# A change to a kernel

A Trainium2 kernel in Tile for eight cores. Each change is traced through the code before it is run; then its result is given, and at the end why.

## The inputs

From the reference program:

~~~python
kernel_name = 'mk_early_fusion_d2_tok_img256_r4_f450c7'
~~~

The reference program's inputs, by name, type and shape, before any split over the cores:

~~~text
x: bfloat16 [8, 64, 128, 64]
txt: bfloat16 [8, 32, 64]
L0_tok_W: bfloat16 [64, 1152]
L0_attn_w_qkv: bfloat16 [64, 192]
L0_attn_b_qkv: bfloat16 [192]
L0_attn_w_out: bfloat16 [64, 64]
L0_attn_b_out: bfloat16 [64]
L0_ffn_gate_w: bfloat16 [64, 16]
L0_ffn_gate_b: bfloat16 [16]
L0_ffn_w1: bfloat16 [16, 64, 128]
L0_ffn_b1: bfloat16 [16, 128]
L0_ffn_w2: bfloat16 [16, 128, 64]
L0_ffn_b2: bfloat16 [16, 64]
L0_ffn_gamma: bfloat16 [64]
L0_ffn_beta: bfloat16 [64]
L1_attn_E: bfloat16 [64, 256]
L1_attn_Dx: bfloat16 [256, 64]
L1_attn_Dy: bfloat16 [256, 64]
L1_ffn_Wg: bfloat16 [8, 64]
L1_ffn_bg: bfloat16 [8]
L1_ffn_W1: bfloat16 [8, 256, 64]
L1_ffn_b1: bfloat16 [8, 256]
L1_ffn_W2: bfloat16 [8, 64, 256]
L1_ffn_b2: bfloat16 [8, 64]
~~~

## The kernel

This version passes the check below.

~~~python
import numpy as np
import ml_dtypes
from concourse import mybir
import concourse.bass as bass
F32 = mybir.dt.float32
BF16 = mybir.dt.bfloat16
ACT = mybir.ActivationFunctionType
ALU = mybir.AluOpType
EPS = 1e-5
T = 1056
NT = 9
SAFE = 87.5
def input_shard_spec():
    b8 = (("core_a", "core_b", "hbm"), None, None)
    return {"x": b8 + (None,), "txt": b8}
def kernel(tc, ins, outs):
    nc = tc.nc
    out = outs[0]
    bfnp = ml_dtypes.bfloat16
    t = np.arange(16)[None, :]
    f = np.arange(9)[:, None]
    dft = np.concatenate([np.cos(2 * np.pi * t * f / 16) / 4, -np.sin(2 * np.pi * t * f / 16) / 4], 0)
    hi = dft.astype(bfnp).astype(np.float32)
    lo = (dft - hi)
    dft2 = np.concatenate([hi, lo], 0)
    dft2 = dft2.reshape(36, 2, 2, 4).transpose(0, 2, 1, 3).reshape(36, 16).astype(bfnp)
    s_ = np.arange(128)[:, None]
    tau = np.arange(256)[None, :]
    m0 = np.where(tau > s_, 0.97 ** (np.maximum(tau - 1 - s_, 0).astype(np.float64)), 0.0).astype(bfnp)
    c_dft = nc.inline_tensor(np.ascontiguousarray(dft2), name="c_dft")
    c_mask = nc.inline_tensor(np.ascontiguousarray(m0), name="c_mask")
    dct = np.broadcast_to(0.97 ** np.arange(256, dtype=np.float64), (128, 256)).astype(bfnp)
    dcs = (0.97 ** (255 - np.arange(256, dtype=np.float64))).reshape(2, 128).T.astype(np.float32)
    c_dct = nc.inline_tensor(np.ascontiguousarray(dct), name="c_dct")
    c_dcs = nc.inline_tensor(np.ascontiguousarray(dcs), name="c_dcs")
    c_idf = nc.inline_tensor(np.eye(128, dtype=np.float32), name="c_idf")
    c_idb = nc.inline_tensor(np.eye(128).astype(bfnp), name="c_idb")
    c_cen = nc.inline_tensor((np.eye(64) - 1.0 / 64).astype(bfnp), name="c_cen")
    from contextlib import ExitStack
    with ExitStack() as es:
        cp = es.enter_context(tc.tile_pool(name="const", bufs=1))
        wp = es.enter_context(tc.tile_pool(name="work", bufs=2))
        pp = es.enter_context(tc.tile_pool(name="pexp", bufs=3))
        ps = es.enter_context(tc.tile_pool(name="ps", bufs=2, space=bass.MemoryType.PSUM))
        dp = es.enter_context(tc.tile_pool(name="dram", bufs=1, space=bass.MemoryType.DRAM))
        def wk(shape, dt=F32):
            tag = "wk"
            if tail_mode[0]:
                wk_ctr[0] += 1
                tag = ("wk", "sc", "wk", "sc", "wk", "O")[wk_ctr[0] % 6]
            n = {"wk": 3, "sc": 2, "O": 1}[tag]
            p = ps.tile(shape, dt, tag=tag, name=tag, bufs=n)
            used = slots[tag]
            if cur[0] and len(used) >= n:
                cur[0].t = max(cur[0].t, touch.get(used[-n], 0.0) + LAT)
                cur[0].eng = None
            used.append(p[:].tensor.name)
            return p
        tail_mode = [False]
        wk_ctr = [0]
        slots = {"wk": [], "sc": [], "O": []}
        touch = {}
        cur = [None]
        def scp(shape=(128, 2, 512), dt=F32):
            return ps.tile(list(shape), dt, tag="sc", name="sc", bufs=2)
        nc.scalar.preload_act_table_set("natural_log_exp_and_others")
        x = ins["x"]
        wl = cp.tile([36, 64, 64], BF16, name="wl")
        wsrc = ins["L0_tok_W"].rearrange("o (r c) -> r o c", c=64)
        nc.sync.dma_start(out=wl[0:18], in_=wsrc)
        nc.scalar.dma_start(out=wl[18:36], in_=wsrc)
        dftt = cp.tile([36, 16], BF16, name="dftt")
        nc.gpsimd.dma_start(out=dftt[:], in_=c_dft[:, :])
        X = cp.tile([128, 17, 4, 64], BF16, name="X")
        xs = x[0].rearrange("c (s tp j) v -> tp c s (j v)", tp=2, j=4)
        for q in range(2):
            for tp in range(2):
                eng = nc.sync if tp == 0 else nc.scalar
                eng.dma_start(out=X[tp * 64:(tp + 1) * 64, q * 8:(q + 1) * 8].rearrange("p s j v -> p s (j v)"), in_=xs[tp, :, q * 8:(q + 1) * 8])
        for tp in range(2):
            nc.gpsimd.dma_start(out=X[tp * 64:(tp + 1) * 64, 16], in_=x[0, :, 127:128, :].to_broadcast([64, 4, 64]))
        idf = cp.tile([128, 128], F32, name="idf")
        nc.gpsimd.dma_start(out=idf[:], in_=c_idf[:, :])
        idb = cp.tile([128, 128], BF16, name="idb")
        nc.sync.dma_start(out=idb[:], in_=c_idb[:, :])
        wqkv = cp.tile([65, 192], BF16, name="wqkv")
        nc.sync.dma_start(out=wqkv[0:64], in_=ins["L0_attn_w_qkv"][:, :])
        nc.sync.dma_start(out=wqkv[64:65], in_=ins["L0_attn_b_qkv"][None, :])
        txb = cp.tile([32, 64], BF16, name="txb")
        nc.sync.dma_start(out=txb[:], in_=ins["txt"][0])
        wo = cp.tile([65, 64], BF16, name="wo")
        nc.sync.dma_start(out=wo[0:64], in_=ins["L0_attn_w_out"][:, :])
        nc.sync.dma_start(out=wo[64:65], in_=ins["L0_attn_b_out"][None, :])
        gw0 = cp.tile([65, 16], BF16, name="gw0")
        nc.sync.dma_start(out=gw0[0:64], in_=ins["L0_ffn_gate_w"][:, :])
        nc.sync.dma_start(out=gw0[64:65], in_=ins["L0_ffn_gate_b"][None, :])
        w1a = cp.tile([128, 16, 128], BF16, name="w1a")
        nc.vector.memset(w1a[64:128], 0.0)
        nc.gpsimd.dma_start(out=w1a[0:64], in_=ins["L0_ffn_w1"].rearrange("e h f -> h e f"))
        nc.gpsimd.dma_start(out=w1a[64:65], in_=ins["L0_ffn_b1"][None, :, :])
        w2a = cp.tile([128, 16, 64], BF16, name="w2a")
        nc.gpsimd.dma_start(out=w2a[:], in_=ins["L0_ffn_w2"].rearrange("e f h -> f e h"))
        b2a = cp.tile([16, 64], BF16, name="b2a")
        nc.sync.dma_start(out=b2a[:], in_=ins["L0_ffn_b2"][:, :])
        gb = cp.tile([128, 2, 64], BF16, name="gb")
        nc.sync.dma_start(out=gb[:, 0], in_=ins["L0_ffn_gamma"][:].partition_broadcast(128))
        nc.sync.dma_start(out=gb[:, 1], in_=ins["L0_ffn_beta"][:].partition_broadcast(128))
        Er = cp.tile([64, 256], BF16, name="Er")
        nc.sync.dma_start(out=Er[:], in_=ins["L1_attn_E"][:, :])
        cen = cp.tile([64, 64], BF16, name="cen")
        nc.sync.dma_start(out=cen[:], in_=c_cen[:, :])
        Dr = cp.tile([128, 4, 64], BF16, name="Dr")
        nc.gpsimd.dma_start(out=Dr[:, 0:2], in_=ins["L1_attn_Dx"].rearrange("(k p) d -> p k d", p=128))
        nc.gpsimd.dma_start(out=Dr[:, 2:4], in_=ins["L1_attn_Dy"].rearrange("(k p) d -> p k d", p=128))
        mask = cp.tile([128, 256], BF16, name="mask")
        nc.sync.dma_start(out=mask[:], in_=c_mask[:, :])
        dct = cp.tile([128, 256], BF16, name="dct")
        nc.sync.dma_start(out=dct[:], in_=c_dct[:, :])
        dcs = cp.tile([128, 2], F32, name="dcs")
        nc.sync.dma_start(out=dcs[:], in_=c_dcs[:, :])
        wgr = cp.tile([8, 64], BF16, name="wgr")
        nc.sync.dma_start(out=wgr[:], in_=ins["L1_ffn_Wg"][:, :])
        gw1 = cp.tile([65, 8], BF16, name="gw1")
        nc.sync.dma_start(out=gw1[64:65], in_=ins["L1_ffn_bg"][None, :])
        W1r = cp.tile([128, 16, 64], BF16, name="W1r")
        nc.gpsimd.dma_start(out=W1r[:], in_=ins["L1_ffn_W1"].rearrange("e (k p) d -> p (e k) d", p=128))
        W2r = cp.tile([64, 8, 256], BF16, name="W2r")
        nc.gpsimd.dma_start(out=W2r[:], in_=ins["L1_ffn_W2"].rearrange("e d h -> d e h"))
        w1b = cp.tile([128, 16, 128], BF16, name="w1b")
        nc.vector.memset(w1b[64:128], 0.0)
        nc.sync.dma_start(out=w1b[64:65], in_=ins["L1_ffn_b1"].rearrange("e (k p) -> (e k) p", p=128)[None, :, :])
        b2b = cp.tile([8, 64], BF16, name="b2b")
        nc.sync.dma_start(out=b2b[:], in_=ins["L1_ffn_b2"][:, :])
        epst = cp.tile([128, 4], F32, name="epst")
        nc.vector.memset(epst[:, 0:1], EPS)
        nc.vector.memset(epst[:, 1:2], EPS * EPS)
        onesb = cp.tile([128, 128], BF16, name="onesb")
        nc.vector.memset(onesb[:], 1.0)
        o64 = cp.tile([64, 1], BF16, name="o64")
        nc.vector.memset(o64[:], 1.0 / 64)
        epsr = cp.tile([128, 256], F32, name="epsr")
        nc.gpsimd.memset(epsr[:], 1e-12)
        x1T = cp.tile([104, T], BF16, name="x1T")
        nc.vector.memset(x1T[64:104], 0.0)
        nc.vector.memset(x1T[64:65], 1.0)
        qM = [cp.tile([128, 2, 4, 256], BF16, name="qM%d" % i) for i in range(2)]
        for i in range(2):
            nc.vector.memset(qM[i][:], 0.0)
        negh = cp.tile([128, NT], F32, name="negh")
        nc.vector.memset(negh[:], -0.5)
        ring = [cp.tile([128, 256], BF16, name="ring%d" % i) for i in range(6)]
        for r_ in ring:
            nc.gpsimd.memset(r_[64:128], 0.0)
            nc.gpsimd.memset(r_[64:65], 1.0)
        rings = list(ring)
        pw = wk([128, 64, 8])
        for o in range(64):
            for tp in range(2):
                nc.tensor.matmul(pw[tp * 64:(tp + 1) * 64, o, :], lhsT=wl[:, o, :], rhs=dftt[:, tp * 8:(tp + 1) * 8], start=True, stop=True, skip_group_check=True)
        weff = cp.tile([128, 8, 64], BF16, name="weff")
        pwv = pw[:].rearrange("p o k -> p k o")
        nc.vector.tensor_copy(weff[:, 0:4], pwv[:, 0:4])
        nc.scalar.copy(weff[:, 4:8], pwv[:, 4:8])
        h = cp.tile([128, NT, 64], F32, name="h")
        emb = cp.tile([128, 32, 16], F32, name="emb")
        for vh in range(2):
            pe = wk([128, 16, 16])
            for k in range(8):
                s, jj = k // 4, k % 4
                for g in range(2):
                    v0 = g * 32 + vh * 16
                    nc.tensor.matmul(pe[g * 64:(g + 1) * 64], lhsT=weff[:, k, :], rhs=X[:, s:s + 16, jj, v0:v0 + 16], start=(k == 0), stop=(k == 7), skip_group_check=True)
            (nc.scalar.copy if vh else nc.vector.tensor_copy)(emb[:, vh * 16:(vh + 1) * 16].rearrange("p v n -> p n v"), pe[:])
        pes = [scp([128, 4, 64]) for g in range(2)]
        for g in range(2):
            for r in range(4):
                nc.tensor.transpose(pes[g][:, r], emb[g * 64:(g + 1) * 64, r * 8:(r + 1) * 8, :].rearrange("p v n -> p (v n)"), idf[g * 64:(g + 1) * 64, g * 64:(g + 1) * 64])
        nc.vector.memset(h[:, 8], 0.0)
        nc.vector.tensor_copy(h[0:32, 8], txb[:])
        wqp = cp.tile([104, 2, 2, 4, 32], BF16, name="wqp")
        nc.vector.memset(wqp[:], 0.0)
        nc.vector.memset(wqp[64:65, 1, :, :, 8:9], 1.0)
        nc.vector.tensor_copy(wqp[96:104, 0, :, :, 8], idb[96:104, 96:104].rearrange("p (h g) -> p h g", h=2))
        for a in range(2):
            nc.vector.tensor_copy(wqp[0:65, a, :, :, 0:8], wqkv[:, a * 64:(a + 1) * 64].rearrange("p (h g d) -> p h g d", h=2, g=4))
        vA = cp.tile([128, 8, 8, 9], BF16, name="vA")
        nc.gpsimd.memset(vA[:], 1.0)
        vX = cp.tile([128, 2, 4, 9], BF16, name="vX")
        nc.gpsimd.memset(vX[:], 0.0)
        kX = cp.tile([128, 2, 128], BF16, name="kX")
        nc.gpsimd.memset(kX[:], 0.0)
        for g in range(4):
            nc.gpsimd.memset(vX[32 * g:32 * g + 32, :, g, 8:9], 1.0)
        wsq = cp.tile([65, 128], BF16, name="wsq")
        nc.vector.tensor_tensor(wsq[:], wqkv[:, 0:128], wqkv[:, 0:128], ALU.mult)
        pb = wk([1, 128])
        nc.tensor.matmul(pb[:], lhsT=onesb[0:65, 0:1], rhs=wsq[:], start=True, stop=True)
        fb = cp.tile([1, 18], F32, name="fb")
        nc.vector.tensor_reduce(out=fb[:, 0:16], in_=pb[:].rearrange("p (h d) -> p h d", d=8), axis=mybir.AxisListType.X, op=ALU.add)
        nc.vector.tensor_tensor(fb[:, 0:8], fb[:, 0:8], fb[:, 8:16], ALU.mult)
        nc.vector.tensor_reduce(out=fb[:, 16:17], in_=fb[:, 0:8], axis=mybir.AxisListType.X, op=ALU.max)
        flag = cp.tile([1, 1], mybir.dt.int32, name="flag")
        nc.vector.tensor_scalar(flag[:], fb[:, 16:17], SAFE, None, ALU.is_gt)
        fv = nc.values_load(flag[0:1, 0:1], engines=(mybir.EngineType.PE, mybir.EngineType.DVE), min_val=0, max_val=1)
        def rsq(dst, src, bias):
            P = src.shape[0]
            nc.scalar.activation(dst, src, ACT.Ln, bias=bias[0:P])
            nc.scalar.activation(dst, dst, ACT.Exp, scale=-0.5)
        def rsq_pool(dst, src, eps):
            P, n = src.shape[0], src.shape[1]
            nc.gpsimd.tensor_scalar(dst, src, eps, 1.0, ALU.add, ALU.mult)
            nc.gpsimd.tensor_tensor(dst, dst, negh[0:P, 0:n], ALU.pow)
        def stats(src, P, nt, nm):
            st = wp.tile([128, NT, 6], F32, name="st" + nm)
            mv = wp.tile([128, NT, 2], F32, name="mv" + nm, bufs=4)
            for i in range(nt):
                nc.vector.bn_stats(st[0:P, i], src[0:P, i])
                nc.vector.bn_aggr(mv[0:P, i], st[0:P, i])
            return mv
        def ln(src, P, nt, nm, act=False, dt=BF16):
            mv = stats(src, P, nt, nm)
            r = wp.tile([128, NT], F32, name="r" + nm, bufs=4)
            if act:
                rsq(r[0:P, 0:nt], mv[0:P, 0:nt, 1], epst[:, 0:1])
            else:
                rsq_pool(r[0:P, 0:nt], mv[0:P, 0:nt, 1], EPS)
            o = wp.tile([128, NT, 64], dt, name="ln" + nm)
            for i in range(nt):
                (nc.vector if act or i == 0 else nc.gpsimd).tensor_scalar(o[0:P, i], src[0:P, i], mv[0:P, i, 0:1], r[0:P, i:i + 1], ALU.subtract, ALU.mult)
            return o, mv, r
        def to_T(src, P, nt, dst, D=64, eng=None):
            for i0 in range(0, nt, 4):
                n = min(4, nt - i0)
                p = wk([128, 1024], BF16)
                for i in range(n):
                    nc.tensor.transpose(p[0:D, i * P:(i + 1) * P], src[0:P, i0 + i], idb[0:P, 0:P])
                (eng or nc.vector.tensor_copy)(dst[:, i0 * P:(i0 + n) * P], p[0:D, 0:n * P])
        x1 = cp.tile([128, NT, 64], BF16, name="x1")
        rr = {}
        for src, i0, n, P in ((h[:, 8:9], 8, 1, 32), (pes[0], 0, 4, 128), (pes[1], 4, 4, 128)):
            mv = stats(src, P, n, "1_%d" % i0)
            r = wp.tile([128, NT], F32, name="r1_%d" % i0)
            rsq(r[0:P, 0:n], mv[0:P, 0:n, 1], epst[:, 0:1])
            if i0 == 4:
                nm = wp.tile([128, NT], F32, name="nm_%d" % i0)
                nc.vector.scalar_tensor_tensor(nm[0:P, 0:n], mv[0:P, 0:n, 0], -1.0, r[0:P, 0:n], ALU.mult, ALU.mult)
                for i in range(n):
                    nc.scalar.activation(x1[0:P, i0 + i], src[0:P, i], ACT.Identity, bias=nm[0:P, i:i + 1], scale=r[0:P, i:i + 1])
            else:
                for i in range(n):
                    nc.vector.tensor_scalar(x1[0:P, i0 + i], src[0:P, i], mv[0:P, i, 0:1], r[0:P, i:i + 1], ALU.subtract, ALU.mult)
        nc.scalar.copy(h[:, 0:4], pes[0][:])
        nc.scalar.copy(h[:, 4:8], pes[1][:])
        def x1_T(i0, n, P):
            to_T(x1[:, i0:i0 + n], P, n, x1T[0:64, i0 * 128:i0 * 128 + n * P])
        qT = cp.tile([128, 2, T], BF16, name="qT")
        kT = cp.tile([128, 2, T], BF16, name="kT")
        def project(a, hf, c0, n, eng):
            p = wk([128, 512])
            nc.tensor.matmul(p[:, 0:n], lhsT=wqp[:, a, hf].rearrange("p g d -> p (g d)"), rhs=x1T[:, c0:c0 + n], start=True, stop=True)
            eng((qT, kT)[a][:, hf, c0:c0 + n], p[:, 0:n])
        with tc.If(fv > 0):
            for i0, n, P in ((8, 1, 32), (0, 4, 128), (4, 4, 128)):
                x1_T(i0, n, P)
            for a in range(2):
                for hf in range(2):
                    for c0, n in ((0, 512), (512, 512), (1024, 32)):
                        project(a, hf, c0, n, nc.vector.tensor_copy)
            for it in range(NT):
                P = min(128, T - it * 128)
                cs = slice(it * 128, it * 128 + P)
                M = wp.tile([128, 8], F32, name="Mx", bufs=1)
                for hf in range(2):
                    for g in range(4):
                        sl = slice(32 * g, 32 * g + 8)
                        p = scp((128, 1024))
                        p2 = wk([128, 32])
                        for ci in range(2):
                            nc.tensor.matmul(p[0:P, ci * 512:(ci + 1) * 512], lhsT=qT[sl, hf, cs], rhs=kT[sl, hf, ci * 512:(ci + 1) * 512], start=True, stop=True)
                        nc.tensor.matmul(p2[0:P], lhsT=qT[sl, hf, cs], rhs=kT[sl, hf, 1024:1056], start=True, stop=True)
                        m1 = wp.tile([128, 2], F32, name="m1")
                        nc.vector.tensor_reduce(out=m1[0:P, 0:1], in_=p[0:P], axis=mybir.AxisListType.X, op=ALU.max)
                        nc.vector.tensor_reduce(out=m1[0:P, 1:2], in_=p2[0:P], axis=mybir.AxisListType.X, op=ALU.max)
                        nc.vector.tensor_scalar(M[0:P, hf * 4 + g:hf * 4 + g + 1], m1[0:P, 0:1], m1[0:P, 1:2], -1.0, ALU.max, ALU.mult)
                p2 = wk([128, 128])
                nc.tensor.transpose(p2[0:8, 0:P], M[0:P], idf[0:P, 0:P])
                nc.vector.tensor_copy(x1T[96:104, cs], p2[0:8, 0:P])
        for i0, n, P in ((0, 4, 128), (4, 4, 128), (8, 1, 32)):
            x1_T(i0, n, P)
        AC, VC = nc.scalar.copy, nc.vector.tensor_copy
        project(1, 0, 0, 512, AC)
        p = wk([128, 2, 256])
        for hf in range(2):
            nc.tensor.matmul(p[:, hf], lhsT=wqp[:, 0, hf].rearrange("p g d -> p (g d)"), rhs=x1T[:, 0:256], start=True, stop=True, skip_group_check=True)
        nc.vector.tensor_copy(qT[:, :, 0:256], p[:])
        project(1, 0, 512, 512, AC)
        def vproj(half):
            p = wk([128, 4, 64])
            for i in range(4):
                m = half * 4 + i
                nc.tensor.matmul(p[:, i], lhsT=x1T[0:65, m * 128:(m + 1) * 128], rhs=wqkv[:, 128:192], start=True, stop=True, skip_group_check=True)
            nc.vector.tensor_copy(vA[:, half * 4:half * 4 + 4, :, 0:8].rearrange("p m h d -> p (m h) d"), p[:].rearrange("p m (h d) -> p (m h) d", d=8))
        def late_qkv():
            vproj(0)
            project(1, 1, 0, 512, VC)
            vproj(1)
            project(1, 1, 512, 512, VC)
            p = wk([128, 2, 2, 32])
            for a, dst in ((1, kT), (0, qT)):
                for hf in range(2):
                    nc.tensor.matmul(p[:, a, hf], lhsT=wqp[:, a, hf].rearrange("p g d -> p (g d)"), rhs=x1T[:, 1024:1056], start=True, stop=True, skip_group_check=True)
            nc.vector.tensor_copy(kT[:, :, 1024:1056], p[:, 1])
            nc.vector.tensor_copy(qT[:, :, 1024:1056], p[:, 0])
            for g in range(4):
                sl = slice(32 * g, 32 * g + 32)
                (nc.vector if g % 2 else nc.gpsimd).tensor_copy(kX[sl, :, 32 * g:32 * g + 32], kT[sl, :, 1024:1056])
            xrep = cp.tile([65, 4, 32], BF16, name="xrep")
            nc.gpsimd.tensor_copy(xrep[:], x1T[0:65, None, 1024:1056].to_broadcast([65, 4, 32]))
            p = wk([128, 64])
            nc.tensor.matmul(p[:], lhsT=xrep[:].rearrange("p a b -> p (a b)"), rhs=wqkv[:, 128:192], start=True, stop=True)
            for g in range(4):
                sl = slice(32 * g, 32 * g + 32)
                nc.vector.tensor_copy(vX[sl, :, g, 0:8], p[sl].rearrange("p (h g d) -> p h g d", h=2, g=4)[:, :, g])
        class Chain:
            def __init__(self, t, gen, prio):
                self.t, self.gen, self.prio, self.eng = t, gen, prio, None
        cur[0] = Chain(0.0, None, 0)
        chains = []
        clk = {"P": 0.0, "V": 0.0, "S": 0.0, "G": 0.0}
        COST = {"P": (0.022, 0.00046), "V": (0.07, 0.00104), "S": (0.07, 0.00083), "G": (0.13, 0.0014)}
        LAT = 0.2
        class Meter:
            def __init__(self, eng, key):
                self.eng, self.key = eng, key
            def __getattr__(self, name):
                fn, key = getattr(self.eng, name), self.key
                def run(*a, **k):
                    o = k["out"] if "out" in k else a[0]
                    c = cur[0]
                    t = c.t + (LAT if c.eng not in (None, key) else 0.0)
                    c.t = book(key, t, cost(key, o))
                    c.eng = key
                    for ap in list(a) + list(k.values()):
                        if isinstance(ap, bass.AP):
                            touch[ap.tensor.name] = c.t
                    return fn(*a, **k)
                return run
        busy = {"V": [], "G": []}
        def book(key, t, d):
            if key not in busy:
                clk[key] = max(t, clk[key]) + d
                return clk[key]
            iv = busy[key]
            i = len(iv)
            while i and iv[i - 1][1] > t:
                i -= 1
            while i < len(iv) and iv[i][0] < t + d:
                t = max(t, iv[i][1])
                i += 1
            iv.insert(i, (t, t + d))
            del iv[:-60]
            clk[key] = max(clk[key], t + d)
            return t + d
        def cost(key, o):
            n = 1
            for d in o.shape[1:]:
                n *= d
            return COST[key][0] + COST[key][1] * n * (TAIL_P if key == "P" and tail_mode[0] else 1.0)
        VE, SE, GE, TE = Meter(nc.vector, "V"), Meter(nc.scalar, "S"), Meter(nc.gpsimd, "G"), Meter(nc.tensor, "P")
        from contextlib import contextmanager
        @contextmanager
        def side():
            c = cur[0]
            t, e = c.t, c.eng
            yield
            c.t, c.eng = t, e
        def spawn(gen, prio, dt=0.0):
            chains.append(Chain(cur[0].t + dt, gen, prio))
        def lighter(n):
            a = max(cur[0].t, clk["S"]) + COST["S"][0] + COST["S"][1] * n + (0.0 if tail_mode[0] else ACT_BIAS)
            v = max(cur[0].t, clk["V"]) + COST["V"][0] + COST["V"][1] * n
            return SE if a < v else VE
        ACT_BIAS = 0.5
        TAIL_P = 1.7
        def relu(dst, src, n):
            if lighter(n) is SE:
                SE.activation(dst, src, ACT.Relu)
            else:
                VE.tensor_scalar(dst, src, 0.0, None, ALU.max)
        def pcopy(dst, src, n=256):
            e = lighter(n)
            (e.copy if e is SE else e.tensor_copy)(dst, src)
        WAIT = "wait"
        def ready(c):
            if c.prio <= 0:
                return c.t
            tag = ("wk", "sc", "wk", "sc", "wk", "O")[(wk_ctr[0] + 1) % 6] if tail_mode[0] else "wk"
            n = {"wk": 3, "sc": 2, "O": 1}[tag]
            used = slots[tag]
            return max(c.t, touch.get(used[-n], 0.0) + LAT) if len(used) >= n else c.t
        DT = cp.tile([64, 4, 128], BF16, name="DT")
        ET = cp.tile([128, 2, 64], BF16, name="ET")
        w2b = cp.tile([128, 16, 64], BF16, name="w2b")
        def prep_weights():
            def wtr(dst, src, P, M, n):
                i = 0
                while i < n:
                    c = min(n - i, 1024 // P, 8)
                    p = wk([128, 1024], BF16)
                    for j in range(c):
                        TE.transpose(p[0:M, j * P:(j + 1) * P], src(i + j), idb[0:P, 0:P])
                    VE.tensor_copy(dst(i, c), p[0:M, 0:c * P])
                    i += c
                    yield
            for c0, n in ((256, 512), (768, 256)):
                for hf in range(2):
                    project(0, hf, c0, n, VE.tensor_copy)
                    yield
            cur[0].prio = 2
            yield from wtr(lambda i, c: DT[:, i:i + c].rearrange("p a b -> p (a b)"), lambda i: Dr[:, i], 128, 64, 4)
            p = wk([128, 2, 64])
            for i in range(2):
                TE.matmul(p[:, i], lhsT=Er[:, i * 128:(i + 1) * 128], rhs=cen[:], start=True, stop=True, skip_group_check=True)
            VE.tensor_copy(ET[:], p[:])
            yield
            yield from wtr(lambda i, c: gw1[0:64, :], lambda i: wgr[:], 8, 64, 1)
            yield from wtr(lambda i, c: w1b[0:64, i:i + c].rearrange("p a b -> p (a b)"), lambda i: W1r[:, i], 128, 64, 16)
            yield from wtr(lambda i, c: w2b[:, i:i + c].rearrange("p a b -> p (a b)"), lambda i: W2r[:, i // 2, (i % 2) * 128:(i % 2 + 1) * 128], 64, 128, 16)
        blocks = [(256 * b, 128, 2, 2 * b) for b in range(4)] + [(1024, 32, 1, 8)]
        TXT = 4
        ATT_ORDER = (0, 1, TXT, 2, 3)
        STEP_US = 1.1
        UNIT_US = 1.2
        B_ACT = ()
        TAIL_ACT = (0, 1, 2, 3)
        TAIL_F = 0.7
        class Att:
            pass
        allitems = [(hf, jt) for hf in range(2) for jt in range(8)]
        qctr = [0]
        def att_prep(bi):
            A = Att()
            A.bi = bi
            t0, P, nt, m0_ = blocks[bi]
            N = P * nt
            A.qm = qM[qctr[0] % 2]
            qctr[0] += 1
            for g in range(4):
                sl = slice(32 * g, 32 * g + 32)
                o, i = A.qm[sl, :, g, 0:N], qT[sl, :, t0:t0 + N]
                if qctr[0] == 1:
                    (VE.tensor_copy, VE.tensor_copy, VE.tensor_copy, GE.tensor_copy)[g](o, i)
                else:
                    GE.tensor_copy(o, i)
            per = 1024 // (4 * N)
            A.steps = [allitems[i0:i0 + per] for i0 in range(0, 16, per)] + [None]
            A.scs = {}
            A.pe = {}
            A.O = None
            return A
        def att_scores(A, st):
            t0, P, nt, m0_ = blocks[A.bi]
            N = P * nt
            sc = scp((128, 1024))
            A.scs[st] = sc
            if True:
                if A.steps[st] is None:
                    for hf in range(2):
                        TE.matmul(sc[:, hf * 512:hf * 512 + N], lhsT=kX[:, hf, :], rhs=qT[:, hf, t0:t0 + N], start=True, stop=True, skip_group_check=True)
                    return
                for ii, (hf, jt) in enumerate(A.steps[st]):
                    gs = 2 if N == 256 else 4
                    for g in range(0, 4, gs):
                        c0 = (ii * 4 + g) * N
                        TE.matmul(sc[:, c0:c0 + gs * N], lhsT=kT[:, hf, jt * 128:(jt + 1) * 128], rhs=A.qm[:, hf, g:g + gs, 0:N], start=True, stop=True, skip_group_check=True)
        def att_exp(A, st):
            t0, P, nt, m0_ = blocks[A.bi]
            N = P * nt
            sc = A.scs.pop(st)
            pe_ = pp.tile([128, 1024], BF16, name="pe_")
            A.pe[st] = pe_
            if A.steps[st] is None:
                pv = pe_[:].rearrange("p (a b) -> p a b", a=2)[:, :, 0:N]
                SE.activation(pv, sc[:].rearrange("p (a b) -> p a b", a=2)[:, :, 0:N], ACT.Exp, scale=0.125)
            else:
                SE.activation(pe_[:], sc[:], ACT.Exp, scale=0.125)
        def att_av(A, st):
            t0, P, nt, m0_ = blocks[A.bi]
            N = P * nt
            if A.O is None:
                A.O = ps.tile([128, nt, 8, 9], F32, tag="O", name="O", bufs=1)
                A.first = True
            def av(o, l, r):
                TE.matmul(o, lhsT=l, rhs=r, start=A.first, stop=False, skip_group_check=True)
                A.first = False
            pe_ = A.pe.pop(st)
            if A.steps[st] is None:
                pv = pe_[:].rearrange("p (a b) -> p a b", a=2)[:, :, 0:N]
                for hf in range(2):
                    for it in range(nt):
                        av(A.O[0:P, it, hf * 4:hf * 4 + 4, :], pv[:, hf, it * P:(it + 1) * P], vX[:, hf])
            else:
                for ii, (hf, jt) in enumerate(A.steps[st]):
                    for g in range(4):
                        for it in range(nt):
                            c0 = (ii * 4 + g) * N + it * P
                            av(A.O[0:P, it, hf * 4 + g, :], pe_[:, c0:c0 + P], vA[:, jt, hf * 4 + g, :])
        def att_norm(A):
            t0, P, nt, m0_ = blocks[A.bi]
            rec = wp.tile([128, nt * 8], F32, name="rec")
            Of = A.O[:].rearrange("p n h d -> p (n h) d")
            VE.reciprocal(rec[0:P], Of[0:P, :, 8])
            A.ao = wp.tile([128, nt, 64], BF16, name="ao", bufs=4)
            VE.tensor_tensor(A.ao[0:P].rearrange("p n (h d) -> p (n h) d", d=8), Of[0:P, :, 0:8], rec[0:P, :, None].to_broadcast([P, nt * 8, 8]), ALU.mult)
        def att_proj(A):
            t0, P, nt, m0_ = blocks[A.bi]
            N = P * nt
            while not rings:
                yield WAIT
            aoT = rings.pop(0)
            sc = wk([128, 512])
            pT = sc[:, 0:256].bitcast(BF16)
            p = sc[:, 256:256 + nt * 64].rearrange("p (n d) -> p n d", d=64)
            for i in range(nt):
                TE.transpose(pT[0:64, i * P:(i + 1) * P], A.ao[0:P, i], idb[0:P, 0:P])
            VE.tensor_copy(aoT[0:64, 0:N], pT[0:64, 0:N])
            yield
            for it in range(nt):
                TE.matmul(p[0:P, it], lhsT=aoT[0:65, it * P:(it + 1) * P], rhs=wo[:], start=True, stop=True, skip_group_check=True)
            rings.append(aoT)
            hb = h[0:P, m0_:m0_ + nt]
            VE.tensor_tensor(hb, hb, p[0:P], ALU.add)
        scr_ctr = [0]
        def tposes(src, P, nt, D=64):
            p = wk([128, 1024], BF16)
            for i in range(nt):
                TE.transpose(p[0:D, i * P:(i + 1) * P], src[0:P, i], idb[0:P, 0:P])
            return p[0:D, 0:nt * P]
        def gate(xT, P, nt, gw, E, nm, tail, res):
            N = P * nt
            p = wk([128, nt, E])
            for it in range(nt):
                TE.matmul(p[0:P, it], lhsT=xT[0:65, it * P:(it + 1) * P], rhs=gw[:], start=True, stop=True, skip_group_check=True)
            lg = wp.tile([128, nt, E], F32, name="lg" + nm, bufs=4)
            VE.tensor_copy(lg[0:P], p[0:P])
            mx = wp.tile([128, nt, 8], F32, name="mx" + nm, bufs=4)
            for it in range(nt):
                VE.max(mx[0:P, it], lg[0:P, it])
            d = wp.tile([128, nt, E], F32, name="d" + nm, bufs=4)
            VE.tensor_tensor(d[0:P], lg[0:P], mx[0:P, :, 0:1].to_broadcast([P, nt, E]), ALU.subtract)
            yield
            SE.activation(d[0:P], d[0:P], ACT.Exp)
            c = wp.tile([128, nt, E], BF16, name="c" + nm, bufs=4)
            for it in range(nt):
                VE.scalar_tensor_tensor(c[0:P, it], lg[0:P, it], mx[0:P, it, 1:2], d[0:P, it], ALU.is_ge, ALU.mult)
            rs = wp.tile([128, nt], F32, name="rs" + nm, bufs=4)
            VE.tensor_reduce(out=rs[0:P], in_=c[0:P], axis=mybir.AxisListType.X, op=ALU.add)
            VE.reciprocal(rs[0:P], rs[0:P])
            res.append((c, rs, cur[0].t))
        ffns = [0]
        FFN_MAX = 3
        def cur_prio():
            return cur[0].prio
        def ffn(xT, P, nt, gw, w1, w2, b2, kpe, nm, tail):
            N = P * nt
            E = 16 // kpe
            while ffns[0] >= FFN_MAX:
                yield WAIT
            ffns[0] += 1
            res = []
            spawn(gate(xT, P, nt, gw, E, nm, tail, res), cur_prio() - 0.5)
            hs = wp.tile([128, 16, N], BF16, name="hs%d" % N, bufs=3)
            last = cur[0].t
            for i0 in range(0, 16, 2):
                p = wk([128, 2, 256])
                for j in range(2):
                    TE.matmul(p[:, j, 0:N], lhsT=w1[:, i0 + j], rhs=xT[:, 0:N], start=True, stop=True, skip_group_check=True)
                with side():
                    relu(hs[:, i0:i0 + 2], p[:, :, 0:N], 2 * N)
                    last = cur[0].t
                yield
            while not res:
                yield WAIT
            rings.append(xT)
            c, rs, tg = res[0]
            with side():
                cur[0].t = max(cur[0].t, tg)
                cT = wp.tile([E, N], BF16, name="cT%s%d" % (nm, N), bufs=3)
                pcopy(cT[:], tposes(c, P, nt, E))
            cur[0].t = max(cur[0].t, last + LAT)
            yield
            prs = []
            for it in range(nt):
                for e0 in range(0, E, 8):
                    yp = wk([128, 8, 64])
                    for e in range(8):
                        for kk in range(kpe):
                            i = (e0 + e) * kpe + kk
                            TE.matmul(yp[0:P, e], lhsT=hs[:, i, it * P:(it + 1) * P], rhs=w2[:, i], start=(kk == 0), stop=(kk == kpe - 1), skip_group_check=True)
                    pr = wp.tile([128, 8, 64], BF16, name="pr", bufs=8)
                    with side():
                        VE.tensor_tensor(pr[0:P], yp[0:P], c[0:P, it, e0:e0 + 8, None].to_broadcast([P, 8, 64]), ALU.mult)
                        last = cur[0].t
                    prs.append((it, pr))
                    yield
            cur[0].t = max(cur[0].t, last + LAT)
            yield
            ffns[0] -= 1
            A = wk([128, nt, 64])
            for it in range(nt):
                TE.matmul(A[0:P, it], lhsT=cT[:, it * P:(it + 1) * P], rhs=b2[:], start=(it == 0), stop=False, skip_group_check=True)
            for ii, (it, pr) in enumerate(prs):
                for e in range(8):
                    TE.matmul(A[0:P, it], lhsT=idb[0:P, 0:P], rhs=pr[0:P, e], start=False, stop=(ii == len(prs) - 1 and e == 7), skip_group_check=True)
            return A, rs
        def ln_steps(src, P, nt, nm, tail, dt=BF16):
            mv = stats(src, P, nt, nm)
            r = wp.tile([128, NT], F32, name="r" + nm, bufs=4)
            if tail_mode[0]:
                yield
                rsq(r[0:P, 0:nt], mv[0:P, 0:nt, 1], epst[:, 0:1])
                yield
            else:
                rsq_pool(r[0:P, 0:nt], mv[0:P, 0:nt, 1], EPS)
                yield
            o = wp.tile([128, nt, 64], dt, name="ln" + nm, bufs=4)
            for i in range(nt):
                VE.tensor_scalar(o[0:P, i], src[0:P, i], mv[0:P, i, 0:1], r[0:P, i:i + 1], ALU.subtract, ALU.mult)
            return o, mv, r
        def stage_ffn0(bi, tail):
            t0, P, nt, m0_ = blocks[bi]
            N = P * nt
            hb = h[:, m0_:m0_ + nt]
            x2, _, _ = yield from ln_steps(hb, P, nt, "2", tail)
            with side():
                GE.tensor_tensor(hb[0:P], hb[0:P], gb[0:P, 1:2].to_broadcast([P, nt, 64]), ALU.add)
            while not rings:
                yield WAIT
            x2T = rings.pop(0)
            pcopy(x2T[0:64, 0:N], tposes(x2, P, nt))
            yield
            A, rs = yield from ffn(x2T, P, nt, gw0, w1a, w2a, b2a, 1, "a", tail)
            y = wp.tile([128, nt, 64], F32, name="y", bufs=4)
            for it in range(nt):
                VE.scalar_tensor_tensor(y[0:P, it], A[0:P, it], rs[0:P, it:it + 1], x2[0:P, it], ALU.mult, ALU.add)
            yield
            yn, _, _ = yield from ln_steps(y, P, nt, "y", tail, dt=F32)
            VE.tensor_tensor(yn[0:P, 0:nt], yn[0:P, 0:nt], gb[0:P, 0:1].to_broadcast([P, nt, 64]), ALU.mult)
            VE.tensor_tensor(hb[0:P], hb[0:P], yn[0:P, 0:nt], ALU.add)
            yield
        xT = cp.tile([128, 2, T], BF16, name="xT")
        R = cp.tile([128, T + 1], F32, name="R")
        VE.memset(R[:, 0:1], 0.0)
        Sf = cp.tile([128, 2, 64], F32, name="Sf")
        l1_scan = [0]
        l1_state = [0]
        def stage_l1(bi, tail):
            t0, P, nt, m0_ = blocks[bi]
            N = P * nt
            hb = h[:, m0_:m0_ + nt]
            while l1_state[0] < bi - 1:
                yield WAIT
            v, mv, r = yield from ln_steps(hb, P, nt, "v", tail)
            vT = wp.tile([64, 256], BF16, name="vT", bufs=4)
            pcopy(vT[:, 0:N], tposes(v, P, nt))
            with side():
                r2 = wp.tile([128, NT], F32, name="rr2", bufs=4)
                GE.tensor_tensor(r2[0:P, 0:nt], r[0:P, 0:nt], r[0:P, 0:nt], ALU.mult)
                GE.tensor_tensor(r2[0:P, 0:nt], r2[0:P, 0:nt], mv[0:P, 0:nt, 1], ALU.mult)
                rsq_pool(r2[0:P, 0:nt], r2[0:P, 0:nt], EPS)
                lnv = wp.tile([128, nt, 64], BF16, name="lvv", bufs=4)
                lnd = wp.tile([128, nt, 64], BF16, name="lnd", bufs=4)
                for it in range(nt):
                    GE.tensor_scalar(lnv[0:P, it], v[0:P, it], r2[0:P, it:it + 1], 1.0, ALU.mult, ALU.mult)
                    if bi != TXT:
                        GE.tensor_scalar(lnd[0:P, it], v[0:P, it], r2[0:P, it:it + 1], dcs[0:P, it:it + 1], ALU.mult, ALU.mult)
            yield
            pu = wk([128, 2, 256])
            for k in range(2):
                TE.matmul(pu[:, k, 0:N], lhsT=DT[:, k], rhs=vT[:, 0:N], start=True, stop=True, skip_group_check=True)
            u = wp.tile([128, 2, 256], BF16, name="u", bufs=3)
            relu(u[:, :, 0:N], pu[:, :, 0:N], 2 * N)
            yield
            while l1_scan[0] != bi:
                yield WAIT
            pU = wk([128, 256])
            for k in range(2):
                TE.matmul(pU[:, 0:N], lhsT=onesb[:], rhs=u[:, k, 0:N], start=(k == 0), stop=(k == 1))
            VE.tensor_tensor_scan(R[:, t0 + 1:t0 + 1 + N], pU[:, 0:N], epsr[:, 0:N], R[:, t0:t0 + 1], ALU.max, ALU.min)
            d = wp.tile([128, 256], F32, name="dd")
            VE.scalar_tensor_tensor(d[:, 0:N], R[:, t0:t0 + N], 0.97e12, pU[:, 0:N], ALU.mult, ALU.add)
            VE.tensor_scalar(d[:, 0:N], d[:, 0:N], 1e-12, None, ALU.max)
            yield
            SE.activation(d[:, 0:N], d[:, 0:N], ACT.Ln)
            bb = wp.tile([128, 256], F32, name="bb")
            SE.activation(bb[:, 0:N], d[:, 0:N], ACT.Exp, scale=-1.0)
            yield
            a = wp.tile([128, 256], F32, name="aa")
            with side():
                GE.tensor_scalar(a[:, 0:N], bb[:, 0:N], 0.97, 1.0, ALU.mult, ALU.mult)
            bu = wp.tile([128, 2, 256], F32, name="bu")
            VE.tensor_tensor(bu[:, :, 0:N], u[:, :, 0:N], bb[:, None, 0:N].to_broadcast([128, 2, N]), ALU.mult)
            for k in range(2):
                init = 0.0 if t0 == 0 else xT[:, k, t0 - 1:t0]
                VE.tensor_tensor_scan(xT[:, k, t0:t0 + N], a[:, 0:N], bu[:, k, 0:N], init, ALU.mult, ALU.add)
            l1_scan[0] += 1
            xd = wp.tile([128, 2, 256], BF16, name="xd")
            with side():
              if bi:
                GE.tensor_tensor(xd[:, :, 0:N], xT[:, :, t0:t0 + N], dct[:, None, 0:N].to_broadcast([128, 2, N]), ALU.mult)
            yield
            Pms = []
            for s in range(nt):
                off = s * 128
                Gs = wk([128, 256])
                for k in range(2):
                    TE.matmul(Gs[0:P, off:N], lhsT=xT[:, k, t0 + off:t0 + off + P], rhs=xT[:, k, t0 + off:t0 + N], start=(k == 0), stop=(k == 1))
                Pm = wp.tile([128, 256], BF16, name="Pm%d" % s, bufs=3)
                VE.tensor_tensor(Pm[0:P, off:N], Gs[0:P, off:N], mask[0:P, 0:N - off], ALU.mult)
                Pms.append(Pm)
            while l1_state[0] != bi:
                yield WAIT
            if bi:
                Sb = wp.tile([128, 2, 64], BF16, name="Sb")
                with side():
                    GE.tensor_copy(Sb[:], Sf[:])
            yield
            As = wk([64, 256])
            if bi:
                for k in range(2):
                    TE.matmul(As[:, 0:N], lhsT=Sb[:, k], rhs=xd[:, k, 0:N], start=(k == 0), stop=False, skip_group_check=True)
            for s in range(nt):
                off = s * 128
                TE.matmul(As[:, off:N], lhsT=lnv[0:P, s], rhs=Pms[s][0:P, off:N], start=(s == 0 and bi == 0), stop=(s == nt - 1), skip_group_check=True)
            aT = wp.tile([64, 256], BF16, name="aT", bufs=4)
            pcopy(aT[:, 0:N], As[:, 0:N])
            yield
            sq = wp.tile([64, 256], BF16, name="sq", bufs=4)
            with side():
              GE.tensor_tensor(sq[:, 0:N], aT[:, 0:N], aT[:, 0:N], ALU.mult)
            py = wk([128, 2, 256])
            for k in range(2):
                TE.matmul(py[:, k, 0:N], lhsT=DT[:, 2 + k], rhs=aT[:, 0:N], start=True, stop=True, skip_group_check=True)
            yy = wp.tile([128, 2, 256], BF16, name="yy")
            VE.scalar_tensor_tensor(yy[:, :, 0:N], py[:, :, 0:N], 0.0, xT[:, :, t0:t0 + N], ALU.max, ALU.mult)
            if bi != TXT:
                xk = wk([128, nt, 2, 128], BF16)
                for it in range(nt):
                    for k in range(2):
                        TE.transpose(xk[:, it, k], xT[:, k, t0 + it * 128:t0 + (it + 1) * 128], idb[:])
                xs_ = wp.tile([128, nt, 2, 128], BF16, name="xs_")
                pcopy(xs_[:], xk[:], 512)
            yield
            pq = wk([128, nt, 66])
            for it in range(nt):
                TE.matmul(pq[0:P, it, 64:65], lhsT=sq[:, it * P:(it + 1) * P], rhs=o64[:], start=True, stop=True, skip_group_check=True)
                for k in range(2):
                    TE.matmul(pq[0:P, it, 0:64], lhsT=yy[:, k, it * P:(it + 1) * P], rhs=ET[:, k], start=(k == 0), stop=(k == 1), skip_group_check=True)
            mw = stats(pq[:, :, 0:64], P, nt, "w")
            rw = wp.tile([128, NT], F32, name="rw", bufs=4)
            VE.scalar_tensor_tensor(rw[0:P, 0:nt], pq[0:P, :, 64], EPS, mw[0:P, 0:nt, 1], ALU.mult, ALU.add)
            if bi != TXT:
                dS = wk([128, 2, 64])
                for k in range(2):
                    for it in range(nt):
                        TE.matmul(dS[:, k], lhsT=xs_[:, it, k], rhs=lnd[:, it], start=(it == 0), stop=(it == nt - 1), skip_group_check=True)
                if bi == 0:
                    VE.tensor_copy(Sf[:], dS[:])
                else:
                    VE.scalar_tensor_tensor(Sf[:], Sf[:], float(0.97 ** 256), dS[:], ALU.mult, ALU.add)
            l1_state[0] += 1
            if tail_mode[0]:
                yield
                rsq(rw[0:P, 0:nt], rw[0:P, 0:nt], epst[:, 1:2])
                yield
            else:
                rsq_pool(rw[0:P, 0:nt], rw[0:P, 0:nt], EPS * EPS)
                yield
            for it in range(nt):
                VE.scalar_tensor_tensor(hb[0:P, it], pq[0:P, it, 0:64], rw[0:P, it:it + 1], hb[0:P, it], ALU.mult, ALU.add)
            yield
        def stage_ffn1(bi, tail):
            t0, P, nt, m0_ = blocks[bi]
            N = P * nt
            hb = h[:, m0_:m0_ + nt]
            x3, _, _ = yield from ln_steps(hb, P, nt, "3", tail)
            while not rings:
                yield WAIT
            x3T = rings.pop(0)
            pcopy(x3T[0:64, 0:N], tposes(x3, P, nt))
            yield
            A, rs = yield from ffn(x3T, P, nt, gw1, w1b, w2b, b2b, 2, "b", tail)
            ob = cp.tile([P, nt, 64], BF16, name="ob%d" % m0_)
            for it in range(nt):
                VE.scalar_tensor_tensor(ob[:, it], A[0:P, it], rs[0:P, it:it + 1], hb[0:P, it], ALU.mult, ALU.add)
            yield
            ev = evs[bi]
            cc.remote_dma_broadcast_einops(ev[:], ob[:], remote_sem=cc.sems[bi], repeat="R p n d -> S p R n d")
            cc.wait_inc(cc.sems[bi], 16, acquire=[ev[:]])
            for it in range(nt):
                nc.sync.dma_start(out=out[:, t0 + it * P:t0 + (it + 1) * P, :].rearrange("r p d -> p r d"), in_=ev[:, :, it])
        def rest(A):
            bi = A.bi
            yield from att_proj(A)
            cur[0].prio = PRIO[bi]
            yield
            yield from stage_ffn0(bi, False)
            yield from stage_l1(bi, False)
            cur[0].prio = PRIO[bi] + 1.5
            yield from stage_ffn1(bi, False)
        PRIO = {0: 2, 1: 3, TXT: 6, 2: 4, 3: 5}
        evs = [cp.tile([b[1], 8, b[2], 64], BF16, name="ev%d" % i) for i, b in enumerate(blocks)]
        with tc.collective(replica_groups=[list(range(8))], shared_outs=[e[:] for e in evs], sems=5) as cc:
            def attn_seq():
                seq = []
                atts = {}
                for bi in ATT_ORDER:
                    seq += [(bi, st) for st in range(3 if bi == TXT else 17)]
                done, ex = {}, {}
                me = cur[0]
                def scores(i):
                    if i < len(seq):
                        bi, st = seq[i]
                        if bi not in atts:
                            atts[bi] = att_prep(bi)
                        att_scores(atts[bi], st)
                        done[i] = me.t
                def expo(i):
                    if i < len(seq):
                        bi, st = seq[i]
                        me.t = done[i]
                        att_exp(atts[bi], st)
                        ex[i] = me.t
                scores(0)
                scores(1)
                late_qkv()
                expo(0)
                yield
                for i, (bi, st) in enumerate(seq):
                    A = atts[bi]
                    expo(i + 1)
                    if st == 8 or (st == 1 and bi == TXT):
                        k = ATT_ORDER.index(bi) + 1
                        if k < len(ATT_ORDER):
                            with side():
                                atts[ATT_ORDER[k]] = att_prep(ATT_ORDER[k])
                    me.t = ex[i]
                    scores(i + 2)
                    me.t = ex[i]
                    att_av(A, st)
                    if st == len(A.steps) - 1:
                        att_norm(A)
                        if bi == ATT_ORDER[-1]:
                            tail_mode[0] = True
                        spawn(rest(A), 1)
                    me.t = ex.get(i + 1, me.t)
                    yield
            chains.append(Chain(3.0, prep_weights(), -1))
            chains.append(Chain(0.0, attn_seq(), 0))
            with tc.manual_schedule(engines={mybir.EngineType.PE, mybir.EngineType.Activation}):
                while chains:
                    now = max(min(ready(c) for c in chains), clk["P"])
                    c = min((c for c in chains if ready(c) <= now), key=lambda c: (c.prio, c.t))
                    cur[0] = c
                    v_ = next(c.gen, "end")
                    if v_ == "end":
                        chains.remove(c)
                    elif v_ == WAIT:
                        others = [o.t for o in chains if o is not c]
                        c.t = max(c.t, min(others)) + 0.1
                        c.eng = None
                print("CLK", clk)
~~~

## The check

Each version is built for the chip and then run in the instruction-level simulator with its race detector on. The run must end, and the outputs must be finite and agree with the reference within bounds. A version can fail by a data race, a semaphore race, a deadlock, NaN or inf, wrong values, a read of memory that it has not written, or a refusal by the build. The simulator fills memory that was never written with NaN and refuses most reads of bytes that still belong to an earlier tile. Tile gives a tile its slot at its first write; tiles of one tag take their slots in the order in which the code first writes them, while other ready work may be reordered; a deadlock over slots is found when the kernel is built. The race detector takes semaphore waits and drains, with what follows from them, as order. Queue order serves between TensorE's matmuls and transposes, except in the row-tile case below; on another engine it does not order a compute instruction's write after an earlier compute instruction's read, whatever the distance. It also counts as data races, when nothing orders them, two engines on one PSUM bank and 32-partition quadrant, reads included; two matmuls from different row tiles of one tiling mode into one bank and quadrant; and two Pool instructions in which different Q7 cores both read or both write the same 16 partitions, the cores being counted from each operand's start partition. A wait on an engine's compute instruction covers its earlier compute instructions. Most reads of SBUF or PSUM bytes last written under another tensor's name are refused, padding included.

## Change 1, to the kernel above

~~~diff
--- before.py
+++ after.py
@@ -381,7 +381,7 @@
             v = max(cur[0].t, clk["V"]) + COST["V"][0] + COST["V"][1] * n
             return SE if a < v else VE
         ACT_BIAS = 0.5
-        TAIL_P = 1.7
+        TAIL_P = 1.0
         def relu(dst, src, n):
             if lighter(n) is SE:
                 SE.activation(dst, src, ACT.Relu)
@@ -564,9 +564,6 @@
         def ffn(xT, P, nt, gw, w1, w2, b2, kpe, nm, tail):
             N = P * nt
             E = 16 // kpe
-            while ffns[0] >= FFN_MAX:
-                yield WAIT
-            ffns[0] += 1
             res = []
             spawn(gate(xT, P, nt, gw, E, nm, tail, res), cur_prio() - 0.5)
             hs = wp.tile([128, 16, N], BF16, name="hs%d" % N, bufs=3)
@@ -605,7 +602,6 @@
                     yield
             cur[0].t = max(cur[0].t, last + LAT)
             yield
-            ffns[0] -= 1
             A = wk([128, nt, 64])
             for it in range(nt):
                 TE.matmul(A[0:P, it], lhsT=cT[:, it * P:(it + 1) * P], rhs=b2[:], start=(it == 0), stop=False, skip_group_check=True)
@@ -631,6 +627,9 @@
             t0, P, nt, m0_ = blocks[bi]
             N = P * nt
             hb = h[:, m0_:m0_ + nt]
+            while ffns[0] >= FFN_MAX:
+                yield WAIT
+            ffns[0] += 1
             x2, _, _ = yield from ln_steps(hb, P, nt, "2", tail)
             with side():
                 GE.tensor_tensor(hb[0:P], hb[0:P], gb[0:P, 1:2].to_broadcast([P, nt, 64]), ALU.add)
@@ -644,6 +643,7 @@
             for it in range(nt):
                 VE.scalar_tensor_tensor(y[0:P, it], A[0:P, it], rs[0:P, it:it + 1], x2[0:P, it], ALU.mult, ALU.add)
             yield
+            ffns[0] -= 1
             yn, _, _ = yield from ln_steps(y, P, nt, "y", tail, dt=F32)
             VE.tensor_tensor(yn[0:P, 0:nt], yn[0:P, 0:nt], gb[0:P, 0:1].to_broadcast([P, nt, 64]), ALU.mult)
             VE.tensor_tensor(hb[0:P], hb[0:P], yn[0:P, 0:nt], ALU.add)
@@ -783,6 +783,9 @@
             t0, P, nt, m0_ = blocks[bi]
             N = P * nt
             hb = h[:, m0_:m0_ + nt]
+            while ffns[0] >= FFN_MAX:
+                yield WAIT
+            ffns[0] += 1
             x3, _, _ = yield from ln_steps(hb, P, nt, "3", tail)
             while not rings:
                 yield WAIT
@@ -794,6 +797,7 @@
             for it in range(nt):
                 VE.scalar_tensor_tensor(ob[:, it], A[0:P, it], rs[0:P, it:it + 1], hb[0:P, it], ALU.mult, ALU.add)
             yield
+            ffns[0] -= 1
             ev = evs[bi]
             cc.remote_dma_broadcast_einops(ev[:], ob[:], remote_sem=cc.sems[bi], repeat="R p n d -> S p R n d")
             cc.wait_inc(cc.sems[bi], 16, acquire=[ev[:]])
@@ -860,7 +864,7 @@
             with tc.manual_schedule(engines={mybir.EngineType.PE, mybir.EngineType.Activation}):
                 while chains:
                     now = max(min(ready(c) for c in chains), clk["P"])
-                    c = min((c for c in chains if ready(c) <= now), key=lambda c: (c.prio, c.t))
+                    c = min((c for c in chains if ready(c) <= now), key=lambda c: (c.prio > 0, c.t))
                     cur[0] = c
                     v_ = next(c.gen, "end")
                     if v_ == "end":
~~~

### Trace

1. Hunks in order.
 - `TAIL_P` 1.7 to 1.0: the modelled PE cost in `cost()` once `tail_mode[0]` is set.
 - `ffn` loses its `ffns[0] >= FFN_MAX` wait, its increment, and the decrement before `A = wk(...)`.
 - `stage_ffn0` takes the count before `ln_steps(..., "2")` and gives it back after `y` and a yield.
 - `stage_ffn1` takes it before `ln_steps(..., "3")` and gives it back after `ob` and a yield.
 - The chain picker's key goes from `(c.prio, c.t)` to `(c.prio > 0, c.t)`. No shape, index, hardware semaphore or operand changes. Emission order changes, and with it the pressure on tags `wk`, `sc`, `O`, `pr`, `hs`, `ln2`, `y`.

2. Moved gate: can the generators wait for ever? A holder of a count needs a ring. There are 6 rings; at most three holders keep one each, and `att_proj` pops and appends within one further step. No holder waits on `l1_state` or `l1_scan`, because those waits are in `stage_l1`, entered after `ffns[0] -= 1`. A WAIT chain moves to `min(others) + 0.1`, so others get picked. Every increment has its decrement, five blocks times two stages. The Python loop ends.

3. Tiles under the gate. `hs256` has 3 slots and is held from the first relu to the last `yp`; three counts cover it. `cT` has 3, covered too. `x2`/`x3` have 4 slots and are now allocated inside the gate, so at most three live. The `lg`, `mx`, `d`, `c`, `rs` tags have 4 each; `rs` is read by `y`, now still inside the count. `y` has 4 slots and outlives the count into `ln_steps(y)`, but its readers need no further `wk` tile. These close on their counts.

4. `pr` has `bufs=8`. Each is written by `VE.tensor_tensor(pr...)` and last read by the PE loop `rhs=pr[0:P, e]`, which runs only after all of that block's `pr` tiles exist. For stage 0 with `nt=2`, `E=16`: two `it` times two `e0`, four tiles. TXT has two. Three full blocks need 12, two full blocks and TXT need 10. What kept this under 8? Not the count of 3. The old key did much of it: with prio 2, 3, 4, the lowest prio that was ready went through its `yp` steps and its `A` before others, and others only filled gaps.

5. New key. All rest chains compare as `(True, c.t)`, so the one with the smallest `t` goes next, and a step that books PE work outside `side()` sets its `t` past the old `clk["P"]`: turns are shared. Attention, prio 0, still precedes. Per attention step of a full block PE costs about 2 x 0.26 + 8 x 0.026 = 0.73 us against 0.92 us for exp, so about 0.2 us is spare, some 3 us per block. Stage 0's FFN needs about 6 us of PE. Backlog builds, and block 0, block 1 and TXT, or later three full blocks, are in `ffn` together.

6. Run it by hand for three full blocks in step. `yp` turns a0 b0 c0, a1 b1 c1, a2 b2 fill 8 `pr` slots with holdings 3, 3, 2. Then c2 is written by PE into a `wk` tile, and its `pr` write on VectorE waits for a slot. The next `pr` writes, a3 and b3, come after c2's in the tag's order, so they wait too. Each block's `A` is emitted only after its fourth tile, so on PE every `A` stands behind the `yp` tiles of c2, a3 and b3, and no `pr` is released until PE is past them. PE is in the manual order, so it stalls once the blocked `yp` tiles fill PSUM. That is a circle.

7. Does a stagger avoid it? If one chain has all four before the ninth, its `A` comes after two more yields, and can still run if a `wk` slot is left; three blocked `yp` tiles would take all three (`bufs` 3). So survival depends on the phase between chains. The modelled `t` has no knowledge of `pr` slots: `ready()` looks only at PSUM tags.

8. `TAIL_P` and the tail tags. `O` has one slot and returns every sixth `wk()` call. In the tail `pq` stays held over `yield`, `rsq(rw...)` on ScalarE, `yield`, then the final read. If another chain writes the next `O` tile and its relu on ScalarE is emitted before that `rsq`, PE waits on `pq`, ScalarE waits on PE, and `rsq` is behind it. ScalarE is in the manual order too: `manual_schedule` lists `Activation` beside `PE`. A cheaper PE estimate and turn-sharing put more calls into that gap. `touch` records only accesses already emitted, so it does not guard this.

9. Values and races. No access is added; Tile orders reads and writes, and l1 order is held by `l1_scan` and `l1_state`. `sems[bi]` stay one per block. Wrong values or NaN are not indicated.

10. Weighing: the gate move is sound, but sharing turns removes the priority that drained one block's `pr` tiles or `pq` before another's. Exact alignment follows from modelled times not computed in full here, so a pass stays possible. The forecast is a cycle over slots, found at build; the `pr` cycle or the tail PSUM cycle comes first.

Verdict before the run: it deadlocks (chance of passing: 36 in 100).

### Result

The version passed the check.

## Why change 1 passed

A near version deadlocked:

~~~text
concourse.bass_interp.DeadlockException: Deadlock detected!
Tile ln2_2619 (needed by I-2620, InstTensorScalarPtr from kernel.py::346) is waiting for a slot of tag 'ln2' (without tag= or offset=, a tile's tag is its name) of pool 'work' (bufs=4); all of that tag's slots are held by ln2_1680, ln2_2450, ln2_2465, ln2_2527.
If the tiles on a line above must be live at the same time, raise bufs= for their tag or give some of them another tag.
Core 0, ins I-2622, InstTensorTensor from kernel.py::346 deadlocked waiting for instruction I-2620, InstTensorScalarPtr from kernel.py::346 to complete in instruction I-2622
[cut]
~~~

From that version to this one:

~~~diff
--- before.py
+++ after.py
@@ -565,7 +565,4 @@
             N = P * nt
             E = 16 // kpe
-            while ffns[0] >= FFN_MAX:
-                yield WAIT
-            ffns[0] += 1
             res = []
             spawn(gate(xT, P, nt, gw, E, nm, tail, res), cur_prio() - 0.5)
@@ -606,5 +603,4 @@
             cur[0].t = max(cur[0].t, last + LAT)
             yield
-            ffns[0] -= 1
             A = wk([128, nt, 64])
             for it in range(nt):
@@ -632,4 +628,7 @@
             N = P * nt
             hb = h[:, m0_:m0_ + nt]
+            while ffns[0] >= FFN_MAX:
+                yield WAIT
+            ffns[0] += 1
             x2, _, _ = yield from ln_steps(hb, P, nt, "2", tail)
             with side():
@@ -645,4 +644,5 @@
                 VE.scalar_tensor_tensor(y[0:P, it], A[0:P, it], rs[0:P, it:it + 1], x2[0:P, it], ALU.mult, ALU.add)
             yield
+            ffns[0] -= 1
             yn, _, _ = yield from ln_steps(y, P, nt, "y", tail, dt=F32)
             VE.tensor_tensor(yn[0:P, 0:nt], yn[0:P, 0:nt], gb[0:P, 0:1].to_broadcast([P, nt, 64]), ALU.mult)
@@ -784,4 +784,7 @@
             N = P * nt
             hb = h[:, m0_:m0_ + nt]
+            while ffns[0] >= FFN_MAX:
+                yield WAIT
+            ffns[0] += 1
             x3, _, _ = yield from ln_steps(hb, P, nt, "3", tail)
             while not rings:
@@ -795,4 +798,5 @@
                 VE.scalar_tensor_tensor(ob[:, it], A[0:P, it], rs[0:P, it:it + 1], hb[0:P, it], ALU.mult, ALU.add)
             yield
+            ffns[0] -= 1
             ev = evs[bi]
             cc.remote_dma_broadcast_einops(ev[:], ob[:], remote_sem=cc.sems[bi], repeat="R p n d -> S p R n d")
~~~

The weak place is tag `ln2`, with `bufs=4`. Each of the five blocks writes one `x2` and reads it last in the `y` line of `stage_ffn0`. The new key `(c.prio > 0, c.t)` shares turns, so several blocks can sit between those two points.

The near version has the same key, but took the count inside `ffn`, after `ln_steps(hb, P, nt, "2", tail)`, and gave it back before `A = wk([128, nt, 64])`. `while ffns[0] >= FFN_MAX` therefore bounded neither end of `x2`'s life. Its message shows that: `ln2_2619` finds all four slots held, so all five blocks were at this stage together. `PE` is in manual order, so the fifth block's transposes likely stand there before the matmuls an earlier `y` needs; the message is cut before it names that link.

Here the wait precedes `ln_steps`, and `ffns[0] -= 1` follows `y`. A new `x2` is written only when at most two others still have their `y` to be emitted, so four slots suffice. In the kernel before the change, the key `(c.prio, c.t)` took the ready chain of lowest `prio`, which favours finishing one block before the next.

The rule, from the code and the message: a slot must be freeable by work that does not stand behind its next claimant.

On a chip. No chip run of this version is shown, and a pass in the simulator leaves that open.

The trace in hindsight. Step 10 went wrong, on a start that step 6 only assumed; step 7 was right that survival depends on the phase between chains. Step 6 took "three full blocks in step" as its start, and step 10 turned that alignment into the forecast, though step 10 itself said the modelled times were "not computed in full". Three full blocks would need 12 `pr` slots against 8, but the printed clock (`book`, `cost`, `c.t`) decides whether their `yp` turns coincide. Attention admits blocks one after another, and the count now holds from `ln_steps` until after `y`, so it spans every `pr`. Replaying that clock would have been the test.

Step 8's circle over `O` also rested on an unshown interleaving. The pass shows that this emitted order meets neither circle; the code has no separate bound of 8 on `pr`, so that margin rests on timing.

Step 3 held the decisive fact, "allocated inside the gate, so at most three live", but closed it without asking what the old gate position would do under the new key. Step 5's 0.73 and 0.92 us are right, and the near version's four holders bear out its backlog.

To carry over. When a scheduler's priority is replaced by turn-sharing, check for each pool tag that relies on an admission count that the count is taken before the tile's first write and returned after its last reader is emitted, and that the tiles of all holders together fit in `bufs`. A circle that needs a particular interleaving is only a possibility until the code's own clock has been replayed.
